# A change to a kernel

A Trainium2 kernel in raw Bass. Each change is traced through the code before it is run; then its result is given, and at the end why.

## The kernel

This version passes the check below. Parts that the changes do not touch are left out, as marked.

~~~python
from contextlib import ExitStack
import concourse.bass as bass
from concourse import mybir
F32 = mybir.dt.float32
F32R = mybir.dt.float32r
I32 = mybir.dt.int32
ALU = mybir.AluOpType
ACT = mybir.ActivationFunctionType
AX = mybir.AxisListType
PE_, DVE_, SP_ = mybir.EngineType.PE, mybir.EngineType.DVE, mybir.EngineType.SP
P = 128
S = 32
TB = P // S
D = 512
KC = D // P
NE, RANK = 8, 16
NHALF = 2
PG = 16
PSZ = 32
L = PG * PSZ
HD = 128
REP = 4
HK2 = 4
HQ2 = REP * HK2
QKV = (HQ2 + 2 * HK2) * P
NP = TB * HK2
BIG = 1e30
SCALE = HD ** -0.5
EPS = 1e-6
MAGIC = 12582912.0
TWO_PI = 6.283185307179586
# ... lines 32 to 34 left out
RSQRT_BITS = 1597463007.0
ROPE_UNITS = 5
ROPE_OPS = 4 * ROPE_UNITS + 13 + 2
CHUNK = 43
RED_OPS = 1 + TB + 1 + 1 + 2 + 3 + 1
TAB_OPS = RED_OPS + 3 + 8
RT_OPS = 13
SN_AT = 12
def adaln_ffn_kernel(nc, x, ids, table, seqlens, w_cond, base_w, router_w, lora_a, lora_b,
                     wq, wk, wv, wo, qnw, knw, k_cache, v_cache, codebook, idx_all,
                     con_a, con_b, out):
    NB = x.shape[0]
    NT = NB * S // P
    NPAGES = k_cache.shape[0]
    NID = w_cond.shape[0]
    NG = idx_all.shape[1]
    CW = codebook.shape[1]
    I = NG * P * CW // (3 * D)
    NI = -(-I // P)
    ILAST = I - (NI - 1) * P
    ROUNDS = NG // CHUNK // 2
    assert NB * S == NT * P and NG % (2 * CHUNK) == 0
    GT = 4
    NGRP = NT // GT
    x_t = x.rearrange("(t b) s d -> t (b s) d", b=TB)
    out_t = out.rearrange("(t b) s d -> t (b s) d", b=TB)
    x1_d = nc.dram_tensor("x1_d", (NT, P, D), F32).ap()
    x1t_d = nc.dram_tensor("x1t_d", (NT + 1, P, D), F32).ap()
    tab_d = nc.dram_tensor("tab_d", (NT + 1, P, 4 * HD), F32).ap()
    qkv_d = nc.dram_tensor("qkv_d", (NT + 1, P, QKV), F32).ap()
    a_d = nc.dram_tensor("a_d", (NT, P, D), F32).ap()
    w_d = nc.dram_tensor("w_d", (P, NG * CW), F32).ap()
    with ExitStack() as ctx:
        def sem(name):
            return ctx.enter_context(nc.semaphore(name))
        bank = [ctx.enter_context(nc.psum_tensor(f"bank{i}", [P, 512], F32)) for i in range(8)]
        base = (nc.sbuf_base + 63) // 64 * 64
        at = [base]
        def sb(name, shape, dt=F32):
            t = nc.alloc_sbuf_tensor_at(name, shape, dt, offset=at[0])
            n = 4
            for s in shape[1:]:
                n *= s
            at[0] += (n + 31) // 32 * 32
            return t
# ... lines 80 to 86 left out
        nat_at = at[0] - 4 * 2048
        phase_at = at[0]
# ... lines 89 to 120 left out
        wgt = sb("wgt", [P, NE])
        end0 = at[0]
        at[0] = phase_at
        wqs = sb("wqs", [P, 2, KC, HQ2 * HD], F32R)
        wkvs = sb("wkvs", [P, 2, KC, 2 * HK2 * HD], F32R)
        xt = [sb(f"xt{i}", [P, KC, P]) for i in range(2)]
        xs2 = [sb(f"xs2_{i}", [P, 2, KC, P], F32R) for i in range(2)]
        tab = [sb(f"tab{i}", [P, 4, HD]) for i in range(2)]
        qn = sb("qn", [P, ROPE_UNITS, REP, HD])
        qb = sb("qb", [P, REP, HD])
        qkf = [sb(f"qkf{i}", [P, ROPE_UNITS, REP, HD]) for i in range(2)]
        proj = [sb(f"proj{i}", [P, QKV]) for i in range(2)]
        ssq = [sb(f"ssq{i}", [P, 20]) for i in range(2)]
        xs = sb("xs", [P, 20])
        xh = sb("xh", [P, 20])
        yy = sb("yy", [P, 20])
        y2 = sb("y2", [P, 20])
        y3 = sb("y3", [P, 20])
        yi = sb("yi", [P, 20], I32)
        end1 = at[0]
        at[0] = nat_at
        ots = sb("ots", [P, 2, HQ2, P], F32R)
        wots = sb("wots", [P, 2, HQ2, D], F32R)
        ktall = sb("ktall", [P, NPAGES, HK2, PSZ])
# ... lines 145 to 148 left out
        pz = sb("pz", [P, TB, HK2, P])
        pnt = sb("pnt", [P, HK2, P])
        sn = [sb(f"sn{i}", [P, NP, S]) for i in range(2)]
        qkv = [sb(f"qkv{i}", [P, QKV]) for i in range(2)]
        on = sb("on", [P, HK2, HD])
        an = sb("an", [P, D])
        mask = sb("mask", [P, L])
# ... lines 156 to 160 left out
        rinv = sb("rinv", [P, NP])
        end1 = max(end1, at[0])
        at[0] = phase_at
        wgt_t = [sb(f"w{n}t", [P, KC, I]) for n in "gu"]
        wdt = sb("wdt", [P, NI, D])
        an4 = sb("an4", [P, GT, D])
        at4 = sb("at4", [P, KC, GT * P])
        ht = sb("ht", [P, NI, GT * P])
        sg = [sb(f"sg{i}", [P, GT * P]) for i in range(2)]
        x1b = [sb(f"x1b{i}", [P, D]) for i in range(2)]
        ob = [sb(f"ob{i}", [P, D]) for i in range(2)]
        assert max(end0, end1, at[0]) <= 229344, (end0, end1, at[0])
        c_ld = sem("c_ld")
        c2_ld = sem("c2_ld")
        nat_full = [sem(f"nat_full{j}") for j in range(4)]
        prep_tr = [sem(f"prep_tr{j}") for j in range(4)]
        prep_ev = [sem(f"prep_ev{j}") for j in range(4)]
        phase = sem("phase")
        gate = {e: sem(f"gate_{e}") for e in ("pool", "act", "dve", "sp", "pe")}
# ... lines 180 to 199 left out
        prep_hi = sem("prep_hi")
        unit_mm, unit_cp, unit_ev = sem("unit_mm"), sem("unit_cp"), sem("unit_ev")
        rope = sem("rope")
        pe_v, v_ev = sem("pe_v"), sem("v_ev")
        pe_tb, tb_ev = sem("pe_tb"), sem("tb_ev")
        proj_st = [sem(f"proj_st{i}") for i in range(2)]
        pad_st = sem("pad_st")
# ... lines 207 to 218 left out
        gi_ld = [sem(f"gi_ld{u}") for u in range(2)]
        gat = [sem(f"gat{u}") for u in range(2)]
        g_st = [sem(f"g_st{u}") for u in range(2)]
        an_ld, pe_at, at_ev = sem("an_ld"), sem("pe_at"), sem("at_ev")
        pe_gu, silu, hm = sem("pe_gu"), sem("silu"), sem("hm")
        pe_dn, out_add = sem("pe_dn"), sem("out_add")
        x1b_ld = [sem(f"x1b_ld{i}") for i in range(2)]
        o_st = [sem(f"o_st{i}") for i in range(2)]
        R_BASE = NID
        R_HALF = NID + 1
        HALF_ROUNDS = 4 + 1 + 1 + 4 + NPAGES // 16
        R_FFN = R_HALF + NHALF * HALF_ROUNDS
        def regs(engine, ap):
            return nc.values_load_multi_w_load_instructions(
                ap, engines=[engine], min_val=0, max_val=63,
                skip_runtime_bounds_check_because="they index a table of 64 pages or fewer")[1]
        def cols(j):
            return bank[j][:].rearrange("p (k c) -> p k c", k=4)
        def cond_dst(i, j):
            return wt_all[:, bass.ds(i, 1), :, j * P:(j + 1) * P].rearrange("p a k c -> p (a k) c"), cols(j)
        def base_dst(j):
            return w_base[:, :, j * P:(j + 1) * P], cols(j)
        def wq_dst(i, j, part):
            return wqs[:, part, :, bass.ds(i * 512 + j * P, P)], cols(j)
        def kv_dst(v, j, part):
            return wkvs[:, part, :, v * 512 + j * P:v * 512 + (j + 1) * P], cols(j)
        def wo_dst(i, j, part):
            return wots[:, part, bass.ds(i * 4 + j, 1), :].rearrange("p a d -> p (a d)"), bank[j][:]
        def qt_of(buf):
            return buf[:, 0:HQ2 * P].rearrange("p (b h r s) -> p b h r s", b=TB, h=HK2, r=REP)
        def kt_of(buf):
            return buf[:, HQ2 * P:(HQ2 + HK2) * P]
        def v_of(buf):
            return buf[:, (HQ2 + HK2) * P:QKV]
        def each_tile(engine, tile):
            tile(0, 0, 0, True, False)
            with engine.Fori(0, NT // 2 - 1) as i:
                tile(i * 2 + 1, i, 1, False, False)
                tile(i * 2 + 2, i + 1, 0, False, False)
            tile(NT - 1, NT // 2 - 1, 1, False, True)
        def each_tile_2(engine, tile):
            tile(0, 0, 0, True, False)
            tile(1, 0, 1, False, False)
            with engine.Fori(1, NT // 2 - 1) as i:
                tile(i * 2, i, 0, False, False)
                tile(i * 2 + 1, i, 1, False, False)
            tile(NT - 2, NT // 2 - 1, 0, False, False)
            tile(NT - 1, NT // 2 - 1, 1, False, True)
        SPLITS = 10
        LOADS = (NT // 2 + 1, NT // 2)
        def kt_dst(i, j):
            return (ktall[:, bass.ds(i * 16 + j * 4, 4)].rearrange("p g h s -> p h g s"),
                    bank[j][:].rearrange("p (h g s) -> p h g s", h=HK2, g=4))
        def ffn_dst(u):
            m, c = divmod(u, NI)
            n = P if c < NI - 1 else ILAST
            if m < 2:
                return wgt_t[m][:, :, c * P:c * P + n], cols(u % 4)[:, :, 0:n]
            return wdt[0:n, c, :], bank[u % 4][0:n, :]
        def xtz_diag(b):
            return xtz[:, :, b * (P + S):b * (P + S) + S]
        block = ctx.enter_context(nc.Block())
        @block.sync
        def _(sp):
            def nat_round(rnd, srcs, whole=False):
                for j, (dst, src) in enumerate(srcs):
                    if not (isinstance(rnd, int) and rnd == 0):
                        sp.wait_ge(prep_tr[3 if whole else j], rnd)
                    sp.dma_start(dst, src).then_inc(nat_full[j], 16)
            sp.dma_start(ident[:], con_a[:, 0:P]).then_inc(c_ld, 16)
            nat_round(0, [(nat[j][:], w_cond[0, j * P:(j + 1) * P, :]) for j in range(4)])
# ... lines 290 to 336 left out
            with sp.Fori(0, NHALF) as h:
                sp.drain().then_inc(phase, 1)
                sp.wait_ge(phase, 8 * h + 4)
                sp.sem_inc(gate["sp"], 1)
# ... lines 341 to 345 left out
                def xt_load(t, par):
                    sp.dma_start(xt[par][:].rearrange("p k c -> p (k c)"),
                                 x1t_d[bass.ds(t, 1)].rearrange("a p d -> (a p) d")).then_inc(xt_ld[par], 16)
                def tab_load(t, par):
                    sp.dma_start(tab[par][:].rearrange("p k c -> p (k c)"),
                                 tab_d[bass.ds(t, 1)].rearrange("a p d -> (a p) d")).then_inc(tab_ld[par], 16)
                def proj_store(t, par):
                    sp.dma_start(qkv_d[bass.ds(t, 1)].rearrange("a p d -> (a p) d"), proj[par][:]).then_inc(proj_st[par], 16)
                for t in range(2):
                    xt_load(t, t)
                    tab_load(t, t)
                def project(t, n, par, first, last):
                    g = h * NT + t
                    if not last:
                        sp.wait_ge(xs_lo, g + 1)
                        sp.sem_inc(gate["sp"], 1)
                        xt_load(t + 2, par)
                        sp.wait_ge(rope, g * ROPE_OPS + 4 * ROPE_UNITS)
                        sp.sem_inc(gate["sp"], 1)
                        tab_load(t + 2, par)
                    if not first:
                        sp.wait_ge(tb_ev, g * ROPE_UNITS + 2)
                        sp.sem_inc(gate["sp"], 1)
                        proj_store(t - 1, 1 - par)
                each_tile_2(sp, project)
                sp.wait_ge(tb_ev, (h + 1) * (NT * ROPE_UNITS) + 2)
                sp.sem_inc(gate["sp"], 1)
                proj_store(NT - 1, 1)
                sp.dma_start(qkv_d[NT], proj[1][:]).then_inc(pad_st, 16)
                for par in range(2):
                    sp.wait_ge(proj_st[par], (h + 1) * (16 * (NT // 2)))
                    sp.sem_inc(gate["sp"], 1)
                sp.wait_ge(pad_st, (h + 1) * 16)
                sp.sem_inc(gate["sp"], 1)
                sp.wait_ge(xt_ld[0], (h + 1) * (16 * LOADS[0]))
                sp.sem_inc(gate["sp"], 1)
                sp.wait_ge(tab_ld[0], (h + 1) * (16 * LOADS[0]))
                sp.sem_inc(gate["sp"], 1)
                sp.drain().then_inc(phase, 1)
                sp.wait_ge(phase, 8 * h + 8)
                sp.sem_inc(gate["sp"], 1)
# ... lines 387 to 393 left out
                def v_load(n, par):
                    pg = regs(SP_, pages[0:1, bass.ds(n * PG, PG)])
                    for j in range(PG):
                        q = j % 4
                        sp.dma_start(vg[par][PSZ * q:PSZ * (q + 1), j // 4, :],
                                     v_cache[bass.ds(pg[j], 1), :, bass.ds(h * HK2, HK2), :]
                                     .rearrange("a s h d -> (a s) (h d)")).then_inc(v_ld[par], 16)
                def qkv_load(t, par):
                    sp.dma_start(qkv[par][:], qkv_d[bass.ds(t, 1)].rearrange("a p d -> (a p) d")).then_inc(qkv_ld[par], 16)
                qkv_load(0, 0)
                qkv_load(1, 1)
                v_load(0, 0)
                v_load(1, 1)
                def sum_load(t):
                    sp.wait_ge(a_st, (h * NT + t + 1) * 16)
                    sp.sem_inc(gate["sp"], 1)
                    sp.dma_start(an[:], a_d[bass.ds(t, 1)].rearrange("a p d -> (a p) d")).then_inc(a_ld, 16)
                def sum_store(t):
                    sp.wait_ge(op_ev, h * NT + t + 1)
                    sp.sem_inc(gate["sp"], 1)
                    sp.dma_start(a_d[bass.ds(t, 1)].rearrange("a p d -> (a p) d"), an[:]).then_inc(a_st, 16)
# ... lines 415 to 421 left out
                            sp.sem_inc(gate["sp"], 1)
# ... lines 423 to 431 left out
                sp.sem_inc(gate["sp"], 1)
            sp.drain().then_inc(phase, 1)
            sp.wait_ge(phase, 8 * NHALF + 4)
            sp.wait_ge(a_st, 16 * (NHALF * NT + 1))
            for u in range(2):
                sp.wait_ge(g_st[u], 16 * ROUNDS)
# ... lines 438 to 440 left out
            for u in range(3 * NI):
                m, c = divmod(u, NI)
                n = P if c < NI - 1 else ILAST
                r, j = R_FFN + u // 4, u % 4
                sp.wait_ge(prep_tr[j], r)
                if m < 2:
                    sp.dma_start(nat[j][0:n, :], wrow[m][c * P:c * P + n, :]).then_inc(nat_full[j], 16)
# ... lines 448 to 450 left out
            def an_load(n):
                sp.dma_start(an4[:], a_d[bass.ds(n * GT, GT)].rearrange("t p d -> p t d")).then_inc(an_ld, 16)
            an_load(0)
            def group(n, last):
                if not last:
                    sp.wait_ge(pe_at, (n + 1) * 4)
                    an_load(n + 1)
                for i in range(GT):
                    sp.wait_ge(out_add, n * GT + i + 1)
                    sp.dma_start(x1b[i % 2][:], x1_d[bass.ds(n * GT + i, 1)].rearrange("a p d -> (a p) d")).then_inc(x1b_ld[i % 2], 16)
                    if i >= 1:
                        sp.wait_ge(out_add, n * GT + i + 2)
                        sp.dma_start(out_t[bass.ds(n * GT + i - 1, 1)].rearrange("a p d -> (a p) d"), ob[(i - 1) % 2][:]).then_inc(o_st[(i - 1) % 2], 16)
                sp.wait_ge(out_add, n * GT + GT + 2)
                sp.dma_start(out_t[bass.ds(n * GT + GT - 1, 1)].rearrange("a p d -> (a p) d"), ob[(GT - 1) % 2][:]).then_inc(o_st[(GT - 1) % 2], 16)
            with sp.Fori(0, NGRP - 1) as n:
                group(n, False)
# ... lines 468 to 472 left out
            def load_numbers(r, u):
                pool.dma_start(gidx[u][:], idx_all[:, bass.ds((r * 2 + u) * CHUNK, CHUNK)]).then_inc(gi_ld[u], 16)
            def store(r, u, more):
                pool.wait_ge(gat[u], (r + 1) * (16 * CHUNK))
                pool.sem_inc(gate["pool"], 1)
                pool.dma_start(w_d[:, bass.ds((r * 2 + u) * (CHUNK * CW), CHUNK * CW)],
                               stage[u][:].rearrange("p n c -> p (n c)")).then_inc(g_st[u], 16)
                if more:
                    load_numbers(r + 1, u)
# ... lines 482 to 505 left out
        def _(act):
            def copy(dst, src):
                return nc.scalar.activation(dst, src, ACT.Copy)
            def prep(rnd, dst):
                for j in (0, 2):
                    act.wait_ge(prep_tr[j], rnd + 1)
                    act.sem_inc(gate["act"], 1)
                    o, i = dst(j)
                    copy(o, i).then_inc(prep_ev[j], 1)
            def prep_high(rnd, dst):
                for j in range(4):
                    act.wait_ge(prep_tr[j], rnd + 1)
                    act.sem_inc(gate["act"], 1)
                    o, i = dst(j)
                    copy(o, i).then_inc(prep_hi, 1)
# ... lines 521 to 533 left out
            def l0(t, cond, nxt, prev):
# ... lines 535 to 537 left out
                if cond:
                    act.wait_ge(pe_cond, t + 1)
                    copy(cn[:], bank[1][:]).then_inc(c_ev, 1)
                if nxt:
                    act.wait_ge(pe_xt, t + 2)
# ... lines 543 to 545 left out
                if prev:
                    act.wait_ge(pe_mt, t)
                    copy(mt[:], bank[5][:, 0:P]).then_inc(mt_ev, 1)
                if cond:
                    act.wait_ge(pe_ct, t + 1)
                    copy(ct[:], bank[2][:]).then_inc(ct_ev, 1)
                if prev:
                    act.wait_ge(pe_x1t, t)
                    if not isinstance(t, int) or t > 1:
                        act.wait_ge(x1t_st, (t - 1) * 16)
                    copy(x1t[:], bank[6][:]).then_inc(x1t_ev, 1)
            l0(0, True, True, False)
            l0(1, True, True, True)
# ... lines 559 to 562 left out
            with act.Fori(0, NHALF) as h:
# ... lines 564 to 571 left out
                def x_high(t, n, par):
                    act.wait_ge(xt_ld[par], (h * LOADS[par] + n + 1) * 16)
                    copy(xs2[par][:, 0], xt[par][:]).then_inc(xs_hi, 1)
                def unit(g, par, u, first):
                    act.wait_ge(unit_mm, g * ROPE_UNITS + u + 1)
                    if not first:
                        act.wait_ge(rope, g * ROPE_OPS + (4 * u + 3 - ROPE_OPS))
                    act.sem_inc(gate["act"], 1)
                    copy(qn[:, u].rearrange("p r d -> p (r d)"), bank[u][:]).then_inc(unit_cp, 1)
                    act.wait_ge(unit_cp, g * ROPE_UNITS + u + 1)
                    for i in range(REP):
                        ins = nc.scalar.activation(bank[u][:, i * HD:(i + 1) * HD], bank[u][:, i * HD:(i + 1) * HD], ACT.Square,
                                                   scale=HD ** -0.5, accum_out=ssq[par][:, 4 * u + i:4 * u + i + 1])
                    ins.then_inc(unit_ev, 1)
                def transposed(g, par, q):
                    act.wait_ge(pe_tb, g * ROPE_UNITS + q + 1)
                    src = bank[6 + (par + q) % 2]
                    if q < 4:
                        copy(qt_of(proj[par])[:, :, q], src[:].rearrange("p (r b s) -> p b r s", r=REP, b=TB)).then_inc(tb_ev, 1)
                    else:
                        copy(kt_of(proj[par]), src[:]).then_inc(tb_ev, 1)
                x_high(0, 0, 0)
                def project(t, n, par, first, last):
                    g = h * NT + t
                    for u in range(ROPE_UNITS):
                        unit(g, par, u, first)
                        if u == 1 and not last:
                            if not first:
                                act.wait_ge(pe_v, g)
                            x_high(t + 1, n + par, 1 - par)
                        if u >= 1 and not first:
                            transposed(g - 1, 1 - par, u - 1)
                    act.wait_ge(pe_v, g + 1)
                    if not (isinstance(t, int) and t < 2):
                        act.wait_ge(proj_st[par], (h * (NT // 2) + n) * 16)
                    act.sem_inc(gate["act"], 1)
                    copy(v_of(proj[par]), bank[5][:]).then_inc(v_ev, 1)
                    if not first:
                        transposed(g - 1, 1 - par, 4)
                each_tile_2(act, project)
# ... lines 612 to 620 left out
                def softmax(g, par, p):
                    b, hh = divmod(p, HK2)
                    act.wait_ge(ttr, g * NP + p + 1)
                    nc.scalar.activation(sm[p % 2][:], sm[p % 2][:], ACT.Exp, bias=mp[:, p:p + 1], scale=-1.0,
                                         accum_out=sumc[:, p:p + 1]).then_inc(ex, 1)
                    nc.scalar.activation(pz[:, b, hh, b * S:(b + 1) * S], sn[par][:, p, :], ACT.Exp, bias=mp[:, p:p + 1], scale=-1.0,
                                         accum_out=sumn[:, p:p + 1]).then_inc(exn, 1)
                def pt_out(g, p):
                    act.wait_ge(pe_t, g * NP + p + 1)
                    copy(pts[p % 2][:].rearrange("p k c -> p (k c)"), bank[2 + p % 2][:]).then_inc(pt_a, 1)
                def ot_high(g, b):
                    act.wait_ge(pe_ot, g * TB + b + 1)
                    copy(ots[:, 0, :, b * S:(b + 1) * S], bank[6][:].rearrange("p (h s) -> p h s", s=S)).then_inc(ot_hi, 1)
                def new_scores(g, par):
                    act.wait_ge(pe_sn, g + 1)
                    copy(sn[par][:].rearrange("p n s -> p (n s)"), bank[7][:]).then_inc(sn_ev, 1)
                new_scores(h * NT, 0)
                act.wait_ge(pz_zero, h + 1)
                act.wait_ge(sn_ev, h * NT + 1)
                softmax(h * NT, 0, 0)
                def attend(t, n, par, first, last):
                    g = h * NT + t
                    for p in range(NP):
# ... lines 644 to 649 left out
                        if p % 4 == 3:
                            act.wait_ge(pe_tn, g * TB + p // 4 + 1)
                            copy(pnt[:].rearrange("p h c -> p (h c)"), bank[6][:]).then_inc(tn_ev, 1)
                        if p % 4 == 2 and p >= 6:
                            ot_high(g, (p - 6) // 4)
# ... lines 655 to 660 left out
            act.drain().then_inc(phase, 1)
            act.wait_ge(phase, 8 * NHALF + 4)
            for u in range(3 * NI):
                if u % 2 == 0:
                    act.wait_ge(prep_tr[u % 4], R_FFN + u // 4 + 1)
                    o, i = ffn_dst(u)
                    copy(o, i).then_inc(prep_ev[u % 4], 1)
            def at_out(n):
                for k in range(KC):
                    act.wait_ge(pe_at, n * KC + k + 1)
                    copy(at4[:, k, :], bank[6 + k % 2][:]).then_inc(at_ev, 1)
            at_out(0)
            def group(n, last):
                for c in range(NI):
                    m = P if c < NI - 1 else ILAST
                    act.wait_ge(pe_gu, n * NI + c + 1)
                    if c >= 2:
                        act.wait_ge(hm, n * NI + c - 1)
                    nc.scalar.activation(sg[c % 2][0:m, :], bank[c % 2][0:m, :], ACT.Silu).then_inc(silu, 1)
                if not last:
                    at_out(n + 1)
            with act.Fori(0, NGRP - 1) as n:
                group(n, False)
            group(NGRP - 1, True)
        @block.tensor
        def _(pe):
            def prep(rnd, cols=4):
                for j in range(4):
                    pe.wait_ge(nat_full[j], (rnd + 1) * 16)
                    if not (isinstance(rnd, int) and rnd == 0):
                        pe.wait_ge(prep_ev[j], rnd)
                    for k in range(4):
                        ins = nc.tensor.transpose(bank[j][:, k * P:(k + 1) * P], nat[j][:, k * P:(k + 1) * P], ident[:])
                    ins.then_inc(prep_tr[j], 1)
            def prep_wo(rnd):
                for j in range(4):
                    pe.wait_ge(nat_full[j], (rnd + 1) * 16)
                    pe.wait_ge(prep_ev[j], rnd)
                for j in range(4):
                    for k in range(4):
                        ins = nc.tensor.transpose(bank[j][:, k * P:(k + 1) * P], nat[k][:, j * P:(j + 1) * P], ident[:])
                    ins.then_inc(prep_tr[j], 1)
            def product(out_, x2, w2, first, last):
                for n, (a, b) in enumerate(((0, 0), (0, 1), (1, 0))):
                    ins = nc.tensor.matmul(out_, x2[:, a], w2[:, b], start=first and n == 0, stop=last and n == 2)
                return ins
            def block_t(dst, src, done):
                for k in range(4):
                    ins = nc.tensor.transpose(dst[:, k * P:(k + 1) * P], src[:, k * P:(k + 1) * P], ident[:])
                ins.then_inc(done, 1)
# ... lines 711 to 718 left out
            for j in range(4):
                pe.wait_ge(prep_ev[j], R_BASE + 1)
            pe.wait_ge(r_ev, 1)
            pe.wait_ge(x_ld, 16)
# ... lines 723 to 793 left out
                def transposed(g, par, q):
                    if q == 0:
                        pe.wait_ge(rope, (g + 1) * ROPE_OPS)
                    pe.wait_ge(tb_ev, g * ROPE_UNITS + (q + 1))
                    block_t(bank[6 + (par + q) % 2], qkf[par][:, (q + 1) % ROPE_UNITS].rearrange("p r d -> p (r d)"), pe_tb)
                def project(t, n, par, first, last):
                    g = h * NT + t
                    for u in range(ROPE_UNITS + 1):
                        unit(g, par, u, first)
                        if u and not first:
                            transposed(g - 1, 1 - par, u - 1)
# ... lines 805 to 816 left out
                def new_scores(g, n, par, free, pairs):
                    if pairs[0] == 0:
                        pe.wait_ge(qkv_ld[par], (h * LOADS[par] + n + 1) * 16)
                    if pairs[0] == 0 and free:
                        pe.wait_ge(sn_ev, g)
                    for p in pairs:
                        b, hh = divmod(p, HK2)
                        ins = nc.tensor.matmul(bank[7][:, p * S:(p + 1) * S], qt_of(qkv[par])[:, b, hh].rearrange("p r s -> p (r s)"),
                                               kt_of(qkv[par])[:, hh * P + b * S:hh * P + (b + 1) * S], start=True, stop=True)
                    if pairs[-1] == NP - 1:
                        ins.then_inc(pe_sn, 1)
                def scores(t, par, p, free=True):
                    b, hh = divmod(p, HK2)
                    if hh == 0:
                        pe.wait_ge(kg_rdy, (h * NB + t * TB + b + 1))
                    if free:
                        pe.wait_ge(ttr, (h * NT + t) * NP + (p - 1))
                    nc.tensor.matmul(bank[p % 2][:], qt_of(qkv[par])[:, b, hh].rearrange("p r s -> p (r s)"),
                                     kg[b % 2][:, hh].rearrange("p g s -> p (g s)"), start=True, stop=True).then_inc(s_mm, 1)
                def values(t, p):
                    g = h * NT + t
                    b, hh = divmod(p, HK2)
                    pe.wait_ge(pt_a, g * NP + p + 1)
                    if hh == 0:
                        pe.wait_ge(v_ld[b % 2], (h * (NB // 2) + t * 2 + b // 2 + 1) * (16 * PG))
                        pe.wait_ge(on_rdy, g * TB + b + 1)
                    for c in range(KC):
                        nc.tensor.matmul(bank[4 + b % 2][:, hh * HD:(hh + 1) * HD], pts[p % 2][:, c, :],
                                         vg[b % 2][:, c, hh * HD:(hh + 1) * HD], start=(hh == 0 and c == 0), stop=False,
                                         skip_group_check=True)
                def values_new(t, par, b):
                    g = h * NT + t
                    pe.wait_ge(tn_ev, g * TB + b + 1)
                    for hh in range(HK2):
                        ins = nc.tensor.matmul(bank[4 + b % 2][:, hh * HD:(hh + 1) * HD], pnt[:, hh, :],
                                               v_of(qkv[par])[:, hh * HD:(hh + 1) * HD], start=False, stop=(hh == HK2 - 1),
                                               skip_group_check=True)
                    ins.then_inc(pe_o, 1)
                def out_t_(t, b):
                    pe.wait_ge(on_rdy, (h * NT + t) * TB + b + 3)
                    block_t(bank[6], on[:].rearrange("p h d -> p (h d)"), pe_ot)
                def out_product(g, part):
                    if part == 0:
                        pe.wait_ge(ot_ev, (g + 1) * TB)
                    for k in range(part * HQ2 // 3, (part + 1) * HQ2 // 3):
                        ins = product(bank[7][:], ots[:, :, k, :], wots[:, :, k, :], k == 0, k == HQ2 - 1)
                    if part == 2:
                        ins.then_inc(pe_op, 1)
# ... lines 865 to 908 left out
            pe.drain().then_inc(phase, 1)
            pe.wait_ge(phase, 8 * NHALF + 4)
            for u in range(3 * NI):
                m, c = divmod(u, NI)
                n = P if c < NI - 1 else ILAST
                r, j = R_FFN + u // 4, u % 4
                pe.wait_ge(nat_full[j], (r + 1) * 16)
                pe.wait_ge(prep_ev[j], r)
                for k in range(4):
                    if m < 2:
                        ins = nc.tensor.transpose(bank[j][:, k * P:k * P + n], nat[j][0:n, k * P:(k + 1) * P], ident[0:n, 0:n])
                    else:
                        ins = nc.tensor.transpose(bank[j][0:n, k * P:(k + 1) * P], nat[j][:, k * P:k * P + n], ident[:])
                ins.then_inc(prep_tr[j], 1)
            def at_in(n):
                pe.wait_ge(an_ld, (n + 1) * 16)
                for k in range(KC):
                    if k >= 2:
                        pe.wait_ge(at_ev, n * KC + k - 1)
                    for i in range(GT):
                        ins = nc.tensor.transpose(bank[6 + k % 2][:, i * P:(i + 1) * P], an4[:, i, k * P:(k + 1) * P], ident[:])
                    ins.then_inc(pe_at, 1)
            at_in(0)
            for j in range(4):
                pe.wait_ge(prep_ev[j], R_FFN + (3 * NI - j + 3) // 4)
            def group(n, last):
                pe.wait_ge(at_ev, n * KC + KC)
                for c in range(NI):
                    m = P if c < NI - 1 else ILAST
                    if c >= 2:
                        pe.wait_ge(hm, n * NI + c - 1)
                    for w in range(2):
                        for k in range(KC):
                            ins = nc.tensor.matmul(bank[2 * w + c % 2][0:m, :], wgt_t[w][:, k, c * P:c * P + m], at4[:, k, :],
                                                   start=(k == 0), stop=(k == KC - 1))
                    ins.then_inc(pe_gu, 1)
                if not last:
                    at_in(n + 1)
                pe.wait_ge(hm, n * NI + NI)
                for i in range(GT):
                    pe.wait_ge(out_add, n * GT + i + 1)
                    for c in range(NI):
                        m = P if c < NI - 1 else ILAST
                        ins = nc.tensor.matmul(bank[4 + i % 2][:], ht[0:m, c, i * P:(i + 1) * P], wdt[0:m, c, :],
                                               start=(c == 0), stop=(c == NI - 1))
                    ins.then_inc(pe_dn, 1)
            with pe.Fori(0, NGRP - 1) as n:
                group(n, False)
            group(NGRP - 1, True)
        @block.vector
        def _(dve):
            V = nc.vector
            def prep(rnd, dst):
                for j in (1, 3):
                    dve.wait_ge(prep_tr[j], rnd + 1)
                    dve.sem_inc(gate["dve"], 1)
                    o, i = dst(j)
                    V.tensor_copy(o, i).then_inc(prep_ev[j], 1)
            def prep_low(rnd, n, dst):
                for j in range(4):
                    dve.wait_ge(prep_hi, n * 4 + (j + 1))
                    dve.sem_inc(gate["dve"], 1)
                    (low, src), high = dst(j, 1), dst(j, 0)[0]
                    V.tensor_tensor(low, src, high.bitcast(F32), ALU.subtract).then_inc(prep_ev[j], 1)
            class Steps:
                def __init__(self, sem_, start):
                    self.sem, self.start, self.n = sem_, start, 0
                def done(self, ins):
                    ins.then_inc(self.sem, 1)
                    self.n += 1
                def wait(self):
                    dve.wait_ge(self.sem, self.start + self.n)
# ... lines 981 to 1071 left out
            with dve.Fori(0, NHALF) as h:
# ... lines 1073 to 1113 left out
                def norm(g, par, part):
                    st = Steps(rope, g * ROPE_OPS + 4 * ROPE_UNITS + 13 + part)
                    if part == 0:
                        st.wait()
                    u0, u1 = (0, 2) if part == 0 else (2, ROPE_UNITS)
                    v = qkf[par][:, u0:u1].rearrange("p u r d -> p (u r) d")
                    st.done(V.tensor_tensor(v, v, yy[:, 4 * u0:4 * u1].unsqueeze(2).to_broadcast([P, 4 * (u1 - u0), HD]), ALU.mult))
                def x_low(g, par):
                    dve.wait_ge(xs_hi, g + 1)
                    V.tensor_tensor(xs2[par][:, 1], xt[par][:], xs2[par][:, 0].bitcast(F32), ALU.subtract).then_inc(xs_lo, 1)
                x_low(h * NT, 0)
                def project(t, n, par, first, last):
                    g = h * NT + t
                    for u in range(ROPE_UNITS):
                        rotate(g, n, par, u)
                        if u == 1 and not last:
                            x_low(g + 1, 1 - par)
                    rsqrt(g, par)
                    norm(g, par, 0)
                    norm(g, par, 1)
# ... lines 1134 to 1145 left out
                def gather(n, par, part):
                    pg = regs(DVE_, pages[0:1, bass.ds(n * PG + part * 8, 8)])
                    for i in range(8):
                        ins = V.tensor_copy(kg[par][:, :, part * 8 + i, :],
                                            ktall[:, bass.ds(pg[i], 1)].rearrange("p a h s -> p (a h) s"))
                    if part:
                        ins.then_inc(kg_rdy, 1)
                def key_mask(t, b, free):
                    g = h * NT + t
                    if free:
                        dve.wait_ge(ttr, g * NP + b * HK2)
                        dve.sem_inc(gate["dve"], 1)
                    V.tensor_scalar(mask[:], keyidx[:], seqf[:, bass.ds(t * TB + b, 1)], BIG, ALU.is_ge, ALU.mult).then_inc(mk, 1)
                def least(t, p, free=True):
                    g = h * NT + t
                    b = p // HK2
                    if p % HK2 == 0:
                        key_mask(t, b, free)
                        dve.wait_ge(mk, g * TB + b + 1)
                        dve.sem_inc(gate["dve"], 1)
                    dve.wait_ge(s_mm, g * NP + p + 1)
                    dve.sem_inc(gate["dve"], 1)
                    V.tensor_tensor_reduce(out=sm[p % 2][:], in0=bank[p % 2][:], in1=mask[:], scale=1.0, scalar=mnew[:, p:p + 1],
                                           op0=ALU.add, op1=ALU.min, accum_out=mp[:, p:p + 1]).then_inc(ttr, 1)
                def out_norm(g, b):
                    c = slice(b * HK2, (b + 1) * HK2)
                    dve.wait_ge(pe_o, g * TB + b + 1)
                    V.tensor_tensor(rsum[:, c], sumc[:, c], sumn[:, c], ALU.add).then_inc(osum, 1)
                    dve.wait_ge(osum, (g * TB + b) * 2 + 1)
                    V.reciprocal(rinv[:, c], rsum[:, c]).then_inc(osum, 1)
                    dve.wait_ge(osum, (g * TB + b) * 2 + 2)
                    V.tensor_tensor(on[:], bank[4 + b % 2][:].rearrange("p (h d) -> p h d", h=HK2),
                                    rinv[:, c].unsqueeze(2).to_broadcast([P, HK2, HD]), ALU.mult).then_inc(on_rdy, 1)
                def ot_low(g, b):
                    dve.wait_ge(ot_hi, g * TB + b + 1)
                    V.tensor_tensor(ots[:, 1, :, b * S:(b + 1) * S], bank[6][:].rearrange("p (h s) -> p h s", s=S),
                                    ots[:, 0, :, b * S:(b + 1) * S].bitcast(F32), ALU.subtract).then_inc(ot_ev, 1)
                def new_least(g, par, free):
                    if free:
                        dve.wait_ge(ttr, g * NP)
                    dve.wait_ge(sn_ev, g + 1)
                    V.tensor_reduce(mnew[:], sn[par][:], AX.X, ALU.min).then_inc(mn, 1)
                def sum_add(g):
                    dve.wait_ge(pe_op, g + 1)
                    dve.wait_ge(a_ld, (g + 1) * 16)
                    V.tensor_tensor(an[:], bank[7][:], an[:], ALU.add).then_inc(op_ev, 1)
# ... lines 1192 to 1228 left out
            dve.drain().then_inc(phase, 1)
            dve.wait_ge(phase, 8 * NHALF + 4)
            for u in range(3 * NI):
                if u % 2:
                    dve.wait_ge(prep_tr[u % 4], R_FFN + u // 4 + 1)
                    o, i = ffn_dst(u)
                    V.tensor_copy(o, i).then_inc(prep_ev[u % 4], 1)
            def group(n):
                for c in range(NI):
                    m = P if c < NI - 1 else ILAST
                    dve.wait_ge(silu, n * NI + c + 1)
                    V.tensor_tensor(ht[0:m, c, :], bank[2 + c % 2][0:m, :], sg[c % 2][0:m, :], ALU.mult).then_inc(hm, 1)
                for i in range(GT):
                    dve.wait_ge(pe_dn, n * GT + i + 1)
                    dve.wait_ge(x1b_ld[i % 2], (n * 2 + i // 2 + 1) * 16)
                    if not isinstance(n, int) or i >= 2:
                        dve.wait_ge(o_st[i % 2], (n * 2 + i // 2) * 16)
                    V.tensor_tensor(ob[i % 2][:], bank[4 + i % 2][:], x1b[i % 2][:], ALU.add).then_inc(out_add, 1)
            group(0)
            with dve.Fori(1, NGRP) as n:
                group(n)
_NAMES = ["x", "itok_B_3_7", "itok_Bx16_0_63", "itok_B_207_1644", "L0_cond_weight", "L0_ffn_base_W", "L0_ffn_router_W",
          "L0_ffn_lora_A", "L0_ffn_lora_B", "L1_cond_Wq", "L1_cond_Wk", "L1_cond_Wv", "L1_cond_Wo", "L1_cond_q_norm_w",
          "L1_cond_k_norm_w", "L1_cond_k_cache", "L1_cond_v_cache", "L1_ffn_codebook"]
def kernel(**inputs):
# ... lines 1254 to 1260 left out
    arrays["con_a"] = np.concatenate([np.eye(P), np.tile(np.arange(L), (P, 1))], 1).astype(np.float32)
    invf = (np.float32(1.0) / np.float32(10000.0) ** (np.arange(0, HD, 2, dtype=np.float32) / np.float32(HD))).astype(np.float32)
    tri = (np.arange(NE)[:, None] > np.arange(NE)[None, :]).astype(np.float32).reshape(-1)
    arrays["con_b"] = np.concatenate([np.tile(invf, (P, 1)), (np.arange(P) % S)[:, None], np.tile(tri, (P, 1))], 1).astype(np.float32)
    args = [nc.dram_tensor(n, a.shape, mybir.dt.from_np(a.dtype), kind="ExternalInput").ap() for n, a in arrays.items()]
    out = nc.dram_tensor("out", (64, S, D), F32, kind="ExternalOutput").ap()
# ... lines 1267 to 1270 left out
~~~

## The check

Each version is built for the chip and then run in the instruction-level simulator with its race detector on. The run must end, and the outputs must be finite and agree with the reference within bounds. A version can fail by a data race, a semaphore race, a deadlock, NaN or inf, wrong values, a read of memory that it has not written, or a refusal by the build. The simulator fills memory that was never written with NaN and refuses most reads of bytes that still belong to an earlier tile.

## Change 1, to the kernel above

~~~diff
--- before.py
+++ after.py
@@ -121,6 +121,8 @@
         wgt = sb("wgt", [P, NE])
         end0 = at[0]
         at[0] = phase_at
+        qkv = [sb(f"qkv{i}", [P, QKV]) for i in range(2)]
+        heads_at = at[0]
         wqs = sb("wqs", [P, 2, KC, HQ2 * HD], F32R)
         wkvs = sb("wkvs", [P, 2, KC, 2 * HK2 * HD], F32R)
         xt = [sb(f"xt{i}", [P, KC, P]) for i in range(2)]
@@ -129,7 +131,6 @@
         qn = sb("qn", [P, ROPE_UNITS, REP, HD])
         qb = sb("qb", [P, REP, HD])
         qkf = [sb(f"qkf{i}", [P, ROPE_UNITS, REP, HD]) for i in range(2)]
-        proj = [sb(f"proj{i}", [P, QKV]) for i in range(2)]
         ssq = [sb(f"ssq{i}", [P, 20]) for i in range(2)]
         xs = sb("xs", [P, 20])
         xh = sb("xh", [P, 20])
@@ -138,7 +139,7 @@
         y3 = sb("y3", [P, 20])
         yi = sb("yi", [P, 20], I32)
         end1 = at[0]
-        at[0] = nat_at
+        at[0] = heads_at
         ots = sb("ots", [P, 2, HQ2, P], F32R)
         wots = sb("wots", [P, 2, HQ2, D], F32R)
         ktall = sb("ktall", [P, NPAGES, HK2, PSZ])
@@ -149,7 +150,6 @@
         pz = sb("pz", [P, TB, HK2, P])
         pnt = sb("pnt", [P, HK2, P])
         sn = [sb(f"sn{i}", [P, NP, S]) for i in range(2)]
-        qkv = [sb(f"qkv{i}", [P, QKV]) for i in range(2)]
         on = sb("on", [P, HK2, HD])
         an = sb("an", [P, D])
         mask = sb("mask", [P, L])
@@ -161,15 +161,18 @@
         rinv = sb("rinv", [P, NP])
         end1 = max(end1, at[0])
         at[0] = phase_at
-        wgt_t = [sb(f"w{n}t", [P, KC, I]) for n in "gu"]
-        wdt = sb("wdt", [P, NI, D])
+        wgus = [sb(f"w{n}s", [P, 2, KC, I], F32R) for n in "gu"]
+        wds = sb("wds", [P, 2, NI, D], F32R)
         an4 = sb("an4", [P, GT, D])
-        at4 = sb("at4", [P, KC, GT * P])
-        ht = sb("ht", [P, NI, GT * P])
+        at4 = sb("at4", [P, 2, KC, GT * P], F32R)
+        ht = sb("ht", [P, 2, NI, GT * P], F32R)
         sg = [sb(f"sg{i}", [P, GT * P]) for i in range(2)]
+        end2 = at[0]
+        at[0] = nat_at
         x1b = [sb(f"x1b{i}", [P, D]) for i in range(2)]
         ob = [sb(f"ob{i}", [P, D]) for i in range(2)]
-        assert max(end0, end1, at[0]) <= 229344, (end0, end1, at[0])
+        assert at[0] == phase_at
+        assert max(end0, end1, end2) <= 229344, (end0, end1, end2)
         c_ld = sem("c_ld")
         c2_ld = sem("c2_ld")
         nat_full = [sem(f"nat_full{j}") for j in range(4)]
@@ -219,8 +222,8 @@
         gi_ld = [sem(f"gi_ld{u}") for u in range(2)]
         gat = [sem(f"gat{u}") for u in range(2)]
         g_st = [sem(f"g_st{u}") for u in range(2)]
-        an_ld, pe_at, at_ev = sem("an_ld"), sem("pe_at"), sem("at_ev")
-        pe_gu, silu, hm = sem("pe_gu"), sem("silu"), sem("hm")
+        an_ld, pe_at, at_hi, at_ev = sem("an_ld"), sem("pe_at"), sem("at_hi"), sem("at_ev")
+        pe_gu, silu, hmul, ht_hi, hm = sem("pe_gu"), sem("silu"), sem("hmul"), sem("ht_hi"), sem("hm")
         pe_dn, out_add = sem("pe_dn"), sem("out_add")
         x1b_ld = [sem(f"x1b_ld{i}") for i in range(2)]
         o_st = [sem(f"o_st{i}") for i in range(2)]
@@ -269,12 +272,12 @@
         def kt_dst(i, j):
             return (ktall[:, bass.ds(i * 16 + j * 4, 4)].rearrange("p g h s -> p h g s"),
                     bank[j][:].rearrange("p (h g s) -> p h g s", h=HK2, g=4))
-        def ffn_dst(u):
+        def ffn_dst(u, part):
             m, c = divmod(u, NI)
             n = P if c < NI - 1 else ILAST
             if m < 2:
-                return wgt_t[m][:, :, c * P:c * P + n], cols(u % 4)[:, :, 0:n]
-            return wdt[0:n, c, :], bank[u % 4][0:n, :]
+                return wgus[m][:, part, :, c * P:c * P + n], cols(u % 4)[:, :, 0:n]
+            return wds[0:n, part, c, :], bank[u % 4][0:n, :]
         def xtz_diag(b):
             return xtz[:, :, b * (P + S):b * (P + S) + S]
         block = ctx.enter_context(nc.Block())
@@ -350,7 +353,7 @@
                     sp.dma_start(tab[par][:].rearrange("p k c -> p (k c)"),
                                  tab_d[bass.ds(t, 1)].rearrange("a p d -> (a p) d")).then_inc(tab_ld[par], 16)
                 def proj_store(t, par):
-                    sp.dma_start(qkv_d[bass.ds(t, 1)].rearrange("a p d -> (a p) d"), proj[par][:]).then_inc(proj_st[par], 16)
+                    sp.dma_start(qkv_d[bass.ds(t, 1)].rearrange("a p d -> (a p) d"), qkv[par][:]).then_inc(proj_st[par], 16)
                 for t in range(2):
                     xt_load(t, t)
                     tab_load(t, t)
@@ -367,16 +370,12 @@
                         sp.wait_ge(tb_ev, g * ROPE_UNITS + 2)
                         sp.sem_inc(gate["sp"], 1)
                         proj_store(t - 1, 1 - par)
+                    if isinstance(t, int) and t == 1:
+                        sp.dma_start(qkv_d[NT], qkv[0][:]).then_inc(pad_st, 16)
                 each_tile_2(sp, project)
                 sp.wait_ge(tb_ev, (h + 1) * (NT * ROPE_UNITS) + 2)
                 sp.sem_inc(gate["sp"], 1)
                 proj_store(NT - 1, 1)
-                sp.dma_start(qkv_d[NT], proj[1][:]).then_inc(pad_st, 16)
-                for par in range(2):
-                    sp.wait_ge(proj_st[par], (h + 1) * (16 * (NT // 2)))
-                    sp.sem_inc(gate["sp"], 1)
-                sp.wait_ge(pad_st, (h + 1) * 16)
-                sp.sem_inc(gate["sp"], 1)
                 sp.wait_ge(xt_ld[0], (h + 1) * (16 * LOADS[0]))
                 sp.sem_inc(gate["sp"], 1)
                 sp.wait_ge(tab_ld[0], (h + 1) * (16 * LOADS[0]))
@@ -400,6 +399,11 @@
                                      .rearrange("a s h d -> (a s) (h d)")).then_inc(v_ld[par], 16)
                 def qkv_load(t, par):
                     sp.dma_start(qkv[par][:], qkv_d[bass.ds(t, 1)].rearrange("a p d -> (a p) d")).then_inc(qkv_ld[par], 16)
+                for par in range(2):
+                    sp.wait_ge(proj_st[par], (h + 1) * (16 * (NT // 2)))
+                    sp.sem_inc(gate["sp"], 1)
+                sp.wait_ge(pad_st, (h + 1) * 16)
+                sp.sem_inc(gate["sp"], 1)
                 qkv_load(0, 0)
                 qkv_load(1, 1)
                 v_load(0, 0)
@@ -451,6 +455,8 @@
             def an_load(n):
                 sp.dma_start(an4[:], a_d[bass.ds(n * GT, GT)].rearrange("t p d -> p t d")).then_inc(an_ld, 16)
             an_load(0)
+            for j in range(4):
+                sp.wait_ge(prep_tr[j], R_FFN + (3 * NI - j + 3) // 4)
             def group(n, last):
                 if not last:
                     sp.wait_ge(pe_at, (n + 1) * 4)
@@ -587,9 +593,9 @@
                     act.wait_ge(pe_tb, g * ROPE_UNITS + q + 1)
                     src = bank[6 + (par + q) % 2]
                     if q < 4:
-                        copy(qt_of(proj[par])[:, :, q], src[:].rearrange("p (r b s) -> p b r s", r=REP, b=TB)).then_inc(tb_ev, 1)
+                        copy(qt_of(qkv[par])[:, :, q], src[:].rearrange("p (r b s) -> p b r s", r=REP, b=TB)).then_inc(tb_ev, 1)
                     else:
-                        copy(kt_of(proj[par]), src[:]).then_inc(tb_ev, 1)
+                        copy(kt_of(qkv[par]), src[:]).then_inc(tb_ev, 1)
                 x_high(0, 0, 0)
                 def project(t, n, par, first, last):
                     g = h * NT + t
@@ -605,7 +611,7 @@
                     if not (isinstance(t, int) and t < 2):
                         act.wait_ge(proj_st[par], (h * (NT // 2) + n) * 16)
                     act.sem_inc(gate["act"], 1)
-                    copy(v_of(proj[par]), bank[5][:]).then_inc(v_ev, 1)
+                    copy(v_of(qkv[par]), bank[5][:]).then_inc(v_ev, 1)
                     if not first:
                         transposed(g - 1, 1 - par, 4)
                 each_tile_2(act, project)
@@ -661,14 +667,17 @@
             act.drain().then_inc(phase, 1)
             act.wait_ge(phase, 8 * NHALF + 4)
             for u in range(3 * NI):
-                if u % 2 == 0:
-                    act.wait_ge(prep_tr[u % 4], R_FFN + u // 4 + 1)
-                    o, i = ffn_dst(u)
-                    copy(o, i).then_inc(prep_ev[u % 4], 1)
+                act.wait_ge(prep_tr[u % 4], R_FFN + u // 4 + 1)
+                o, i = ffn_dst(u, 0)
+                copy(o, i).then_inc(prep_hi, 1)
             def at_out(n):
                 for k in range(KC):
                     act.wait_ge(pe_at, n * KC + k + 1)
-                    copy(at4[:, k, :], bank[6 + k % 2][:]).then_inc(at_ev, 1)
+                    copy(at4[:, 0, k, :], bank[6 + k % 2][:]).then_inc(at_hi, 1)
+            def ht_high(n, c):
+                m = P if c < NI - 1 else ILAST
+                act.wait_ge(hmul, n * NI + c + 1)
+                copy(ht[0:m, 0, c, :], sg[c % 2][0:m, :]).then_inc(ht_hi, 1)
             at_out(0)
             def group(n, last):
                 for c in range(NI):
@@ -677,6 +686,9 @@
                     if c >= 2:
                         act.wait_ge(hm, n * NI + c - 1)
                     nc.scalar.activation(sg[c % 2][0:m, :], bank[c % 2][0:m, :], ACT.Silu).then_inc(silu, 1)
+                    if c:
+                        ht_high(n, c - 1)
+                ht_high(n, NI - 1)
                 if not last:
                     at_out(n + 1)
             with act.Fori(0, NGRP - 1) as n:
@@ -936,11 +948,11 @@
                 for c in range(NI):
                     m = P if c < NI - 1 else ILAST
                     if c >= 2:
-                        pe.wait_ge(hm, n * NI + c - 1)
+                        pe.wait_ge(hmul, n * NI + c - 1)
                     for w in range(2):
                         for k in range(KC):
-                            ins = nc.tensor.matmul(bank[2 * w + c % 2][0:m, :], wgt_t[w][:, k, c * P:c * P + m], at4[:, k, :],
-                                                   start=(k == 0), stop=(k == KC - 1))
+                            ins = product(bank[2 * w + c % 2][0:m, :], wgus[w][:, :, k, c * P:c * P + m], at4[:, :, k, :],
+                                          k == 0, k == KC - 1)
                     ins.then_inc(pe_gu, 1)
                 if not last:
                     at_in(n + 1)
@@ -949,8 +961,8 @@
                     pe.wait_ge(out_add, n * GT + i + 1)
                     for c in range(NI):
                         m = P if c < NI - 1 else ILAST
-                        ins = nc.tensor.matmul(bank[4 + i % 2][:], ht[0:m, c, i * P:(i + 1) * P], wdt[0:m, c, :],
-                                               start=(c == 0), stop=(c == NI - 1))
+                        ins = product(bank[4 + i % 2][:], ht[0:m, :, c, i * P:(i + 1) * P], wds[0:m, :, c, :],
+                                      c == 0, c == NI - 1)
                     ins.then_inc(pe_dn, 1)
             with pe.Fori(0, NGRP - 1) as n:
                 group(n, False)
@@ -1229,24 +1241,38 @@
             dve.drain().then_inc(phase, 1)
             dve.wait_ge(phase, 8 * NHALF + 4)
             for u in range(3 * NI):
-                if u % 2:
-                    dve.wait_ge(prep_tr[u % 4], R_FFN + u // 4 + 1)
-                    o, i = ffn_dst(u)
-                    V.tensor_copy(o, i).then_inc(prep_ev[u % 4], 1)
-            def group(n):
+                dve.wait_ge(prep_hi, NHALF * SPLITS * 4 + u + 1)
+                (low, src), high = ffn_dst(u, 1), ffn_dst(u, 0)[0]
+                V.tensor_tensor(low, src, high.bitcast(F32), ALU.subtract).then_inc(prep_ev[u % 4], 1)
+            def at_low(n):
+                for k in range(KC):
+                    dve.wait_ge(at_hi, n * KC + k + 1)
+                    V.tensor_tensor(at4[:, 1, k, :], bank[6 + k % 2][:], at4[:, 0, k, :].bitcast(F32), ALU.subtract).then_inc(at_ev, 1)
+            def ht_low(n, c):
+                m = P if c < NI - 1 else ILAST
+                dve.wait_ge(ht_hi, n * NI + c + 1)
+                V.tensor_tensor(ht[0:m, 1, c, :], sg[c % 2][0:m, :], ht[0:m, 0, c, :].bitcast(F32), ALU.subtract).then_inc(hm, 1)
+            at_low(0)
+            def group(n, last):
                 for c in range(NI):
                     m = P if c < NI - 1 else ILAST
                     dve.wait_ge(silu, n * NI + c + 1)
-                    V.tensor_tensor(ht[0:m, c, :], bank[2 + c % 2][0:m, :], sg[c % 2][0:m, :], ALU.mult).then_inc(hm, 1)
+                    V.tensor_tensor(sg[c % 2][0:m, :], bank[2 + c % 2][0:m, :], sg[c % 2][0:m, :], ALU.mult).then_inc(hmul, 1)
+                    if c:
+                        ht_low(n, c - 1)
+                ht_low(n, NI - 1)
+                if not last:
+                    at_low(n + 1)
                 for i in range(GT):
                     dve.wait_ge(pe_dn, n * GT + i + 1)
                     dve.wait_ge(x1b_ld[i % 2], (n * 2 + i // 2 + 1) * 16)
                     if not isinstance(n, int) or i >= 2:
                         dve.wait_ge(o_st[i % 2], (n * 2 + i // 2) * 16)
                     V.tensor_tensor(ob[i % 2][:], bank[4 + i % 2][:], x1b[i % 2][:], ALU.add).then_inc(out_add, 1)
-            group(0)
-            with dve.Fori(1, NGRP) as n:
-                group(n)
+            group(0, False)
+            with dve.Fori(1, NGRP - 1) as n:
+                group(n, False)
+            group(NGRP - 1, True)
 _NAMES = ["x", "itok_B_3_7", "itok_Bx16_0_63", "itok_B_207_1644", "L0_cond_weight", "L0_ffn_base_W", "L0_ffn_router_W",
           "L0_ffn_lora_A", "L0_ffn_lora_B", "L1_cond_Wq", "L1_cond_Wk", "L1_cond_Wv", "L1_cond_Wo", "L1_cond_q_norm_w",
           "L1_cond_k_norm_w", "L1_cond_k_cache", "L1_cond_v_cache", "L1_ffn_codebook"]
~~~

### Trace

1. The hunks in order.
   - Allocation: `qkv` moves to `phase_at` and `proj` goes. The attention set starts at `heads_at`. FFN buffers become two-part F32R. `x1b` and `ob` move to `nat_at`.
   - Semaphores: `at_hi`, `hmul` and `ht_hi` are new.
   - `ffn_dst` takes a part.
   - SP: `proj_store` reads `qkv`. The pad store to `qkv_d[NT]` moves from the end of the phase to tile 1 and reads `qkv[0]`. The `proj_st` and `pad_st` waits move past the phase barrier. A `prep_tr` wait precedes the FFN groups.
   - ACT: the projection copies target `qkv`. The FFN copies give high parts, and `ht_high` is new.
   - PE: gate, up and down use `product`, and the bank wait becomes `hmul`.
   - DVE: it writes low parts. `group` gets `last`, and the final trip is peeled as `group(NGRP - 1, True)`.

2. Space. QKV = 24·128 = 3072 floats, so two `qkv` buffers take 24576 bytes. The attention set now begins after them rather than on `nat`, so its end moves up 8192 bytes. The `nat` region is 4·2048 = 8192 bytes, and `x1b` plus `ob` are 4·2048, so `assert at[0] == phase_at` holds. `phase_at` and `I` come from unprinted lines and inputs, so the totals cannot be formed.

3. Does the pad store lose protection by moving? First trips of the projection in half h = 0.
   - SP at t = 0 issues `xt_load(2, 0)` and `tab_load(2, 0)`.
   - SP at t = 1 issues `xt_load(3, 1)` and `tab_load(3, 1)`, waits `tb_ev`, issues `proj_store(0, 0)`, then `sp.dma_start(qkv_d[NT], qkv[0][:]).then_inc(pad_st, 16)`.
   - The pad DMA reads all of `qkv[0]`, including the V columns 2560 to 3071.

4. The next writer of `qkv[0]` is ACT at t = 2, par = 0, n = 1: `copy(v_of(qkv[par]), bank[5][:])`. Its waits are `pe_v` ≥ 3 and `proj_st[par]` ≥ (0 + 1)·16. The second is met by `proj_store(0, 0)` alone, because the pad store increments `pad_st`. Does anything else in tile 2 imply that the pad has finished? The x and table loads of tile 2 were issued at SP's t = 0. `x_high(3)` needs `xt_load(3)`, issued at t = 1 before the pad. So no printed wait on ACT's path derives from an event after the pad's issue, far less its completion.

5. Could queue order supply it? The pad follows `proj_store(0)` on SP, and the awaited completion is that of the earlier DMA, so even FIFO completion would not cover the later one. The Trainium skill's DMA page says completion is not FIFO per issuing engine, and that the full completion count is what shows a transfer has landed. Could an unseen line wait on `pad_st`? The diff prints its only change of wait, moved after the projection. In the old kernel the increment came after all tiles, so a tile-2 wait for this half's pad would have hung that kernel. The read by the pad and ACT's write of `qkv[0]` are therefore unordered. First finding: a data race in SBUF.

6. Does the moved `proj_st`/`pad_st` wait open another hole? The `phase` barrier now passes with stores still reading `qkv`. Attention's other buffers begin at `heads_at`, clear of `qkv`, and the writers of `qkv`, `qkv_load(0, 0)` and `qkv_load(1, 1)`, follow the waits `proj_st` ≥ (h + 1)·16·(NT // 2) and `pad_st` ≥ (h + 1)·16. Those lines also order the DRAM reads of `qkv_d`. SP's lines between the barrier and these waits are partly left out and are not judged.

7. FFN weight preparation. ACT increments `prep_hi` once per unit, and DVE waits `NHALF * SPLITS * 4 + u + 1`, that is 80 + u + 1, consistent with ten split rounds of four per half. DVE increments `prep_ev[u % 4]` after both readers of the bank, so PE's `pe.wait_ge(prep_ev[j], r)` covers reuse.

8. `x1b` over `nat`. SP waits `prep_tr[j]` ≥ R_FFN + (3·NI − j + 3)//4, which is the number of units with u % 4 = j. The transposes have thus read `nat` before any `x1b` load, and `ob` is first written after `pe_dn`, which follows PE's transposes in order. This holds.

9. Gate and up banks: PE at c waits `hmul` ≥ n·NI + c − 1, so product c − 2 is done. That product followed `silu`, so both banks are free. `sg[c % 2]` is rewritten only after `hm` ≥ n·NI + c − 1, the low part of c − 2. For c = 0 and 1 of the next group, PE's wait `hm` ≥ n·NI + NI precedes the `pe_gu` that ACT awaits. No cycle appears: DVE does product c, then low part c − 1, whose `ht_high(n, c - 1)` follows silu c on ACT.

10. `at4`: the transposes of group n + 1 follow gate and up on PE, and the Trainium skill says matmuls complete in program order, so ACT's overwrite after `pe_at` is safe. Banks 6 and 7 are released by `at_ev`, which the low-part subtraction raises last. The subtraction takes one PSUM and one SBUF input, which VectorE permits.

11. The peeled DVE trip. The guard is `if not isinstance(n, int) or i >= 2:` before `dve.wait_ge(o_st[i % 2], (n * 2 + i // 2) * 16)`. Previously n was an int only for group 0, where `ob[0]` and `ob[1]` had no earlier store. Now n = NGRP − 1 is also a Python int, so i = 0 and i = 1 of the last group skip the wait.
   - The previous group's i = 2 and i = 3 results are stored from `ob[0]` and `ob[1]` by SP, incrementing `o_st`.
   - Last group, i = 0: DVE waits `pe_dn` and `x1b_ld[0]`, then writes `ob[0]`.

12. Does `x1b_ld` stand in for `o_st`? SP issues the store of `ob[0]`, i = 2, before the next group's x1b load, but that load's semaphore tells only of the load. SP's `group` never waits on `o_st`, and PE's loop over `range(GT)` waits only `out_add`. The store's read of `ob[0]` and DVE's overwrite are unordered, likewise for `ob[1]`. Second finding, of the same kind; it could also corrupt output rows.

13. Ranking. The pad-store race is met first, in the first projection half at tile 2. It follows from absent ordering on any schedule, whether or not the DMA happens to finish early. The `ob` race comes in the last FFN group. Both are SBUF data races, so the race detector is expected to report one. The remaining doubt is the unseen space total, which the build would check earlier.

Verdict before the run: it fails with a data race (chance of passing: 4 in 100).

### Result

The version failed with a data race.

~~~text
RaceCondition: Single-core race (core 0)
WRITE(qkv0_94) without proper synchronization with prior op READ(qkv0_94) that updates pad_st to 16, but this WRITE only waited on pad_st >= 0. The prior op is SDMA packets on HWDGE queue of SP (qSPDynamicHW) engines 0,1,2,3,4,5,6,7,8,9,10,11,12,13,14,15 (#151 on engine 0).
Prior Instruction I-414 :  SP DMACopy out=[dt.float32@qkv_d_set+6291456:[[3072, 128], [1, 3072]]] in=[dt.float32@qkv0_94_set:[[3072, 128], [1, 3072]]] queue=qSPDynamicHW mode=Copy oob_is_err=True cce_op=AluOpType.bypass single_packet=False ant_dge_precooked=True  update:S[pad_st]+=16
Current Instruction I-4705 : ACT Activation out=[dt.float32@qkv0_94_set+2560:[[3072, 128], [1, 512]]] in=[dt.float32@bank5_set:[[512, 128], [1, 512]], 0, 1, 0] func=ActivationFunctionType.Copy  update:S[v_ev]++1
~~~

## Trying a fix

Steps 3 to 5 found this: I-414 is the pad store into `qkv_d[NT]` reading `qkv0_94`. I-4705, from column 2560, is ACT's V copy, which waited on pad_st >= 0. ACT needs a `pad_st` wait beside its `proj_st` wait. The guard of step 11 is mended too.

~~~diff
--- before.py
+++ after.py
@@ -611,4 +611,5 @@
                     if not (isinstance(t, int) and t < 2):
                         act.wait_ge(proj_st[par], (h * (NT // 2) + n) * 16)
+                        act.wait_ge(pad_st, (h + 1) * 16)
                     act.sem_inc(gate["act"], 1)
                     copy(v_of(qkv[par]), bank[5][:]).then_inc(v_ev, 1)
@@ -1267,5 +1268,5 @@
                     dve.wait_ge(pe_dn, n * GT + i + 1)
                     dve.wait_ge(x1b_ld[i % 2], (n * 2 + i // 2 + 1) * 16)
-                    if not isinstance(n, int) or i >= 2:
+                    if not (isinstance(n, int) and n == 0) or i >= 2:
                         dve.wait_ge(o_st[i % 2], (n * 2 + i // 2) * 16)
                     V.tensor_tensor(ob[i % 2][:], bank[4 + i % 2][:], x1b[i % 2][:], ALU.add).then_inc(out_add, 1)
~~~

SP issues the pad at tile 1 of each half without needing tile 2, so ACT's wait for (h + 1) * 16 orders the overwrite and closes no cycle. The last group waits for 2 * n stores per `ob` buffer, a count SP has already queued. No space is added. Left-out lines, likely including the waits that end attention's loads into `qkv`, are the remaining risk, since the first fault stopped the run early. Chance of passing: 83 in 100.

The patched version passed the check.

The run confirms that the `pad_st` wait cures the race; it was not run on a chip. ACT's V copy at tile 2 gives up overlap with the pad's read; on par 1 the wait adds nothing. "The guard of step 11 is mended too" is false: the `x1b_ld` wait already covered `ob`, so that hunk only adds a wait for an order that was already there, and no run tested it alone. The forecast's "likely including the waits" guesses at left-out lines.

## Why change 1 failed

The deciding rule is on the Trainium skill's DMA page: a DMA's read of its source is shown to be over by its own full count or by that of a later DMA on the same queue and engines. `proj_st` belongs to an earlier one. Before the change the pad read `proj[1]` after the last tile, and SP waited on `pad_st` before the phase barrier.

On a chip the pad row could mix two tiles.

The trace in hindsight. The forecast before the first run was right, and steps 3 to 5 decided it.

Step 12 is false: "that load's semaphore tells only of the load". SP issues each `ob` store before the next x1b load for the same slot. Both move 128 partitions, so k = 16, on the same queue. Within one ring a later packet's write comes after an earlier packet's read, so the load's full count shows on all 16 engines that the store has read `ob`. DVE's wait on `x1b_ld[i % 2]` therefore covers that read.

Step 11's reading of the skipped wait is right, but the "Second finding" drawn from it in step 12 is not a race, and step 13's "Both are SBUF data races" is false too: there is one. The patched version changes that guard as well, so its pass does not decide the point; the order of the issues does.

Step 2's doubt about space is settled, since the build succeeded.

To carry over. When a DMA read of a reused buffer is moved earlier and has its own semaphore, check that the next compute instruction that writes the buffer is ordered, directly or through another engine's wait, after that full count or after the full count of a later DMA on the same queue and engines; an earlier store's count does not cover it.
